# A change to a kernel

A Trainium2 kernel in Tile for eight cores. Each change is traced through the code before it is run; then its result is given, and at the end why.

## The inputs

From the reference program:

~~~python
kernel_name = 'mk_audio_tower_d1_tok_aud1d512_400009'
~~~

The reference program's inputs, by name, type and shape, before any split over the cores:

~~~text
x: bfloat16 [32, 160000]
L0_attn_W_Q: bfloat16 [8, 512, 64]
L0_attn_W_K: bfloat16 [8, 512, 64]
L0_attn_W_V: bfloat16 [8, 512, 64]
L0_attn_W_G: bfloat16 [512, 512]
L0_attn_W_O: bfloat16 [512, 512]
L0_attn_gn_weight: bfloat16 [512]
L0_attn_gn_bias: bfloat16 [512]
L0_ffn_W: bfloat16 [256, 512]
L0_ffn_B_param: bfloat16 [256, 512]
L0_ffn_attn_cos: bfloat16 [256, 512]
L0_ffn_attn_sin: bfloat16 [256, 512]
L0_ffn_proj_cos_w: bfloat16 [512, 256]
L0_ffn_proj_sin_w: bfloat16 [512, 256]
~~~

## The kernel

This version passes the check below.

~~~python
import math
from contextlib import ExitStack
import numpy as np
import ml_dtypes
from concourse import mybir
import concourse.bass as bass
BF = mybir.dt.bfloat16
F32 = mybir.dt.float32
I32 = mybir.dt.int32
I16 = mybir.dt.int16
ACT = mybir.ActivationFunctionType
ALU = mybir.AluOpType
AX = mybir.AxisListType.X
NB, S, D, H, DH, NN = 4, 313, 512, 8, 64, 256
P = 105
SP = 315
TP = 106
FC = np.array([0.0, 0.1532, 0.2637, 0.3713, 0.4763, 0.5776, 0.6745, 0.7654, 0.8473, 0.9168, 0.9685, 0.9965])
FS = np.array([0.1111, 0.2217, 0.3315, 0.4394, 0.5444, 0.646, 0.7424, 0.8305, 0.9064, 0.9641, 0.9959])
NE, NO = len(FC), len(FS)
NK = NE + NO
NJ = 16
XMAX = math.sqrt(511.0)
TURN = 65536.0
def input_shard_spec():
    r = ("core_a", "core_b", "hbm")
    return {
        "x": (r, None),
        "L0_ffn_W": (None, r),
        "L0_ffn_B_param": (None, r),
        "L0_ffn_attn_cos": (None, r),
        "L0_ffn_attn_sin": (None, r),
    }
def _interp():
    xs = XMAX * np.cos(np.linspace(0, np.pi / 2, 700))
    w = np.sin(np.linspace(0, np.pi / 2, 500))
    pts, mats = [], []
    for f, nodes, off in ((np.cos, FC, 0.0), (np.sin, FS, 0.5)):
        target = f(np.outer(xs, w))
        lw = np.linalg.lstsq(f(np.outer(xs, nodes)), target, rcond=None)[0]
        xj = (np.arange(NJ) + off) / (NJ - 0.5) * XMAX * 1.5
        b = f(np.outer(xj, w))
        c = np.linalg.solve(b @ b.T + (7e-5) ** 2 * len(w) * np.eye(NJ), b @ lw.T)
        pts.append(xj)
        mats.append(c)
    return pts, mats
def _consts():
    k = np.arange(D)[:, None].astype(np.float64)
    t = np.arange(D)[None, :].astype(np.float64)
    dct = np.cos(np.pi * (2.0 * t + 1.0) * k / (2.0 * D)) * np.sqrt(2.0 / D)
    dct[0] = np.sqrt(1.0 / D)
    sv = (np.arange(0, DH, 2) + 0.4 * DH) / (1.4 * DH)
    pos = np.arange(SP).astype(np.float64)
    scale = sv[None, :] ** (pos / 512.0)[:, None]
    inv = 1.0 / 10000.0 ** (np.arange(DH // 2) / (DH // 2))
    ang = pos[:, None] * inv[None, :]
    tabs = []
    for sc in (scale, 1.0 / scale):
        for fn in (np.cos, np.sin):
            tabs.append(np.tile((fn(ang) * sc).T, (4, 1)))
    xpos = np.stack(tabs, axis=1)
    gam = 1.0 - np.exp(np.linspace(math.log(1.0 / 32), math.log(1.0 / 512), H))
    dist = np.abs(np.arange(5 * P)[None, :] - 2 * P - np.arange(P)[:, None])
    dm = gam[None, :, None] ** dist[:, None]
    pts, mats = _interp()
    cm = np.zeros((32, NK))
    cm[:NJ, :NE] = mats[0]
    cm[NJ:, NE:] = mats[1]
    sc = np.concatenate(pts) / (2 * np.pi)
    ph = np.concatenate([np.full(NJ, 0.25), np.zeros(NJ)])
    fconst = np.concatenate([np.tile(cm, (4, 1)), np.tile(sc, 4)[:, None], np.tile(ph, 4)[:, None], 6.283185 * np.tile(ph, 4)[:, None], np.eye(128)], axis=1)
    bf = lambda a: np.ascontiguousarray(a).astype(ml_dtypes.bfloat16)
    return dict(
        dct=bf(dct.T),
        xpos=bf(xpos),
        dm=bf(dm),
        ident=bf(np.eye(128)),
        fconst=np.ascontiguousarray(fconst).astype(np.float32),
    )
def kernel(tc, ins, outs):
    nc = tc.nc
    V, A, G, T = nc.vector, nc.scalar, nc.gpsimd, nc.tensor
    out = outs[0]
    groups = [list(range(8))]
    cst = {k: nc.inline_tensor(v, name=k) for k, v in _consts().items()}
    MF = NK * 2 * 128
    wall = nc.dram_tensor("wall", [2, 8, 64, MF], BF)
    wdr = nc.dram_tensor("wdr", [128, 128], F32)
    gath = [[nc.dram_tensor("gath%d_%d" % (b, t), [P, 8, D], BF) for t in range(3)] for b in range(NB - 1)]
    left, right = ExitStack(), ExitStack()
    def pool(name, bufs, side="left"):
        return (left if side == "left" else right).enter_context(tc.sbuf_pool(name=name, bufs=bufs, side=side, reuse_waits="tile"))
    with left:
        keep, k2, small = pool("keep", 1), pool("k2", 2), pool("small", 4)
        wa, a2, a1, b2, b1 = pool("wa", 1, "right"), pool("a2", 2, "right"), pool("a1", 1, "right"), pool("b2", 2, "right"), pool("b1", 1, "right")
        psc = left.enter_context(tc.psum_pool(name="psc", bufs=2, reuse_waits="tile"))
        pg = left.enter_context(tc.psum_pool(name="pg", bufs=2, reuse_waits="tile"))
        pacc = left.enter_context(tc.psum_pool(name="pacc", bufs=4, reuse_waits="tile"))
        prep_stack = ExitStack()
        prep = prep_stack.enter_context(tc.sbuf_pool(name="prep", bufs=4))
        prep1 = prep_stack.enter_context(tc.sbuf_pool(name="prep1", bufs=1))
        early = [True]
        turn = {"g": 0, "sc": 0}
        def bank(shape, dt, name, kind="g"):
            own = pg if kind == "g" else psc
            turn[kind] += 1
            if early[0] and turn[kind] % 4 >= 2:
                return pacc.tile(shape, dt, name=name + "_e", tag="acc")
            return own.tile(shape, dt, name=name, tag=kind)
        def load_x(b):
            xn_ = a2.tile([P, 3, D], BF, name="xnat")
            G.memset(xn_[:, 2], 0.0)
            nc.sync.dma_start(out=xn_[:, 0:2], in_=ins["x"][b, 0:2 * P * D].rearrange("(t p d) -> p t d", p=P, d=D))
            nc.sync.dma_start(out=xn_[0:102, 2], in_=ins["x"][b, 2 * P * D:312 * D].rearrange("(p d) -> p d", d=D))
            nc.sync.dma_start(out=xn_[102:103, 2, 0:256], in_=ins["x"][b:b + 1, 312 * D:160000])
            return xn_
        def load_heads(nm):
            raw = prep.tile([128, H, 4, DH], BF, name="wraw", tag="wr", bufs=3)
            nc.sync.dma_start(out=raw[:].rearrange("p h a e -> p h (a e)"), in_=ins[nm][:, :, :].rearrange("h (p a) e -> p h (a e)", a=4))
            return raw
        nat = prep1.tile([128, 4, 2, 64], BF, name="nat")
        nats = ("L0_ffn_W", "L0_ffn_B_param", "L0_ffn_attn_cos", "L0_ffn_attn_sin")
        for i in range(4):
            nc.sync.dma_start(out=nat[:, i], in_=ins[nats[i]][:, :].rearrange("(j n) d -> n j d", j=2))
        ident = keep.tile([128, 128], BF, name="ident")
        nc.scalar.dma_start(out=ident[:], in_=cst["ident"][:, :])
        x0 = load_x(0)
        dct = wa.tile([128, 4, D], BF, name="dct")
        nc.scalar.dma_start(out=dct[:], in_=cst["dct"][:, :].rearrange("(p a) k -> p a k", a=4))
        fconst = keep.tile([128, NK + 3 + 128], F32, name="fconst")
        nc.scalar.dma_start(out=fconst[:], in_=cst["fconst"][:, :])
        identf = fconst[:, NK + 3:]
        qraw = load_heads("L0_attn_W_Q")
        kraw = load_heads("L0_attn_W_K")
        xpos = wa.tile([128, 4, SP], BF, name="xpos")
        nc.sync.dma_start(out=xpos[:], in_=cst["xpos"][:, :, :])
        wg = wa.tile([128, 4, D], BF, name="wg")
        dm = wa.tile([P, H, 5 * P], BF, name="dm")
        wo = wa.tile([128, 4, D], BF, name="wo")
        gnb = keep.tile([128, 2, 4], BF, name="gnb")
        pnat = prep1.tile([128, 2, 4, NN], BF, name="pnat")
        vraw_ = []
        def late_loads():
            vraw_.append(load_heads("L0_attn_W_V"))
            nc.sync.dma_start(out=wg[:], in_=ins["L0_attn_W_G"][:, :].rearrange("(p a) k -> p a k", a=4))
            nc.sync.dma_start(out=dm[:], in_=cst["dm"][:, :, :])
            nc.sync.dma_start(out=wo[:], in_=ins["L0_attn_W_O"][:, :].rearrange("(a p) k -> p a k", p=128))
            nc.sync.dma_start(out=gnb[:, 0], in_=ins["L0_attn_gn_weight"][:].rearrange("(a p) -> p a", p=128))
            nc.sync.dma_start(out=gnb[:, 1], in_=ins["L0_attn_gn_bias"][:].rearrange("(a p) -> p a", p=128))
            nc.sync.dma_start(out=pnat[:, 0], in_=ins["L0_ffn_proj_cos_w"][:, :].rearrange("(a p) n -> p a n", p=128))
            nc.sync.dma_start(out=pnat[:, 1], in_=ins["L0_ffn_proj_sin_w"][:, :].rearrange("(a p) n -> p a n", p=128))
        wv = wa.tile([128, 4, H, DH], BF, name="wv")
        wq = wa.tile([128, 4, 2, 2, 4, 32], BF, name="wq")
        wk = wa.tile([128, 4, 2, 2, 4, 32], BF, name="wk")
        gn = keep.tile([128, 2, 4], F32, name="gn")
        pbufs = [wa.tile([P, 3, SP], BF, name="pb%d" % i) for i in range(4)]
        projT = keep.tile([128, 4, D], BF, name="projT")
        bias = keep.tile([128, 4], F32, name="bias")
        ones = keep.tile([128, 1], BF, name="ones")
        s = keep.tile([128, 4, SP], BF, name="s")
        def prepare_weights():
            for raw, dst in ((qraw, wq), (kraw, wk)):
                for a in range(4):
                    for e in range(2):
                        G.tensor_copy(dst[:, a, e], raw[:, :, a].rearrange("p (g h) (i e) -> p g h i e", g=2, e=2)[:, :, :, :, e])
            for pb in pbufs:
                G.memset(pb[:, :, S:SP], 0.0)
            V.memset(ones[:], 1.0)
            V.memset(s[:, :, S:SP], 0.0)
        def prepare_wv():
            vraw = vraw_[0]
            vr = vraw[:].rearrange("p h a e -> p (h a) e")
            vm = small.tile([128, 32], F32, name="vm")
            V.reduce_sum(vm[:], vr, axis=AX)
            V.tensor_scalar(vm[:], vm[:], 1.0 / DH, None, ALU.mult)
            for a in range(4):
                G.tensor_tensor(wv[:, a], vraw[:, :, a], vm[:].rearrange("p (h a) -> p a h", a=4)[:, a].unsqueeze(2).to_broadcast([128, H, DH]), ALU.subtract)
        ph_e, ph_s = [], []
        dep = mybir.DependencyInfo(mybir.DependencyClass.NoSync, mybir.DependencyReason.DATA)
        def after(inst, others):
            for o in others:
                tc.add_manual_dep(inst.ins, o.ins.name, dep, reason="activation table phase")
            return inst
        def new_phase():
            ph_e.append([])
            ph_s.append([])
        def in_e(inst):
            if len(ph_s) > 1:
                after(inst, ph_s[-2])
            ph_e[-1].append(inst)
        def in_s(inst):
            after(inst, ph_e[-1])
            ph_s[-1].append(inst)
        def rstd_of(var, shape):
            n = shape[1]
            ve = small.tile(shape, F32, name="ve%d" % n)
            V.tensor_scalar(ve[:], var, 1e-5, None, ALU.add)
            r = small.tile(shape, F32, name="rs%d" % n)
            V.tensor_scalar(r[:].bitcast(I32), ve[:].bitcast(I32), -0.5, 1597463007.0, ALU.mult, ALU.add)
            q = small.tile(shape, F32, name="rq%d" % n)
            for _ in range(3):
                V.tensor_tensor(q[:], r[:], r[:], ALU.mult)
                V.scalar_tensor_tensor(q[:], q[:], -0.5, ve[:], ALU.mult, ALU.mult)
                V.scalar_tensor_tensor(r[:], q[:], 1.5, r[:], ALU.add, ALU.mult)
            return r
        def transposed(dst, src):
            for j in range(2):
                ps = bank([128, 2, 3, TP], BF, name="tp")
                for a in range(2):
                    for t in range(3):
                        T.transpose(ps[:, a, t, 0:P], src[:, t].rearrange("s (p a) -> s a p", a=4)[:, 2 * j + a], ident[:P, :P])
                A.activation(dst[:, 2 * j:2 * j + 2].rearrange("p a (t q) -> p a t q", t=3), ps[:, :, :, 0:P], ACT.Copy)
                yield 0.35, 1.2 * j, 1.0
        def layernorm_stats(src, tag):
            mv = small.tile([P, 3, 2], F32, name="mv" + tag)
            for t in range(3):
                st = small.tile([P, 6], F32, name="st" + tag)
                V.bn_stats(st[:], src[:, t])
                V.bn_aggr(mv[:, t], st[:])
            r = rstd_of(mv[:, :, 1], [P, 3])
            return mv, r
        def front(b, xn_, res):
            xT = a1.tile([128, 4, SP], BF, name="xT")
            yield from transposed(xT, xn_)
            h = b2.tile([P, 3, D], F32, name="h")
            for t in range(3):
                ps = bank([128, D], F32, name="mm")
                for a in range(4):
                    T.matmul(ps[:P], lhsT=xT[:, a, t * P:(t + 1) * P], rhs=dct[:, a], start=a == 0, stop=a == 3)
                A.activation(h[:, t], ps[:P], ACT.Copy)
                if t < 2:
                    yield 1.05, 0.0, 0.9
            mv, r = layernorm_stats(h, "1")
            xln = a1.tile([P, 3, D], BF, name="xln")
            for t in range(3):
                V.tensor_scalar(xln[:, t], h[:, t], mv[:, t, 0:1], r[:, t:t + 1], ALU.subtract, ALU.mult)
            yield 1.05, 8.0, 0.9
            yield None
            xnT = a1.tile([128, 4, SP], BF, name="xnT")
            yield from transposed(xnT, xln)
            qk = []
            for wi, w in enumerate((wq, wk)):
                raw = a1.tile([128, 2, 2, SP], BF, name="qkraw")
                for e in range(2):
                    for g in range(2):
                        ps = bank([128, D], F32, name="mm")
                        for a in range(4):
                            T.matmul(ps[:, :SP], lhsT=w[:, a, e, g].rearrange("p h i -> p (h i)"), rhs=xnT[:, a], start=a == 0, stop=a == 3)
                        A.activation(raw[:, e, g], ps[:, :SP], ACT.Copy)
                        yield 0.65, 0.0, 0.7
                pc = a1.tile([128, 2, 2, SP], BF, name="pc")
                pq = a1.tile([128, 2, 2, SP], BF, name="pq")
                flat = lambda ap: ap.rearrange("p e g s -> p (e g) s")
                V.tensor_tensor(flat(pc[:]), flat(raw[:]), xpos[:, 2 * wi].unsqueeze(1).to_broadcast([128, 4, SP]), ALU.mult)
                V.tensor_tensor(flat(pq[:]), flat(raw[:]), xpos[:, 2 * wi + 1].unsqueeze(1).to_broadcast([128, 4, SP]), ALU.mult)
                dst = a2.tile([128, 2, 2, SP], BF, name="qk%d" % wi)
                E = G if wi else V
                E.tensor_tensor(dst[:, 0], pc[:, 0], pq[:, 1], ALU.subtract)
                E.tensor_tensor(dst[:, 1], pc[:, 1], pq[:, 0], ALU.add)
                qk.append(dst)
            yield None
            v = b2.tile([P, 3, H, DH], BF, name="v")
            for t in range(3):
                ps = bank([128, D], F32, name="mm")
                for a in range(4):
                    T.matmul(ps[:P], lhsT=xnT[:, a, t * P:(t + 1) * P], rhs=wv[:, a].rearrange("p h e -> p (h e)"), start=a == 0, stop=a == 3)
                A.activation(v[:, t].rearrange("p h e -> p (h e)"), ps[:P], ACT.Copy)
                yield 1.05, 0.0, 0.9
            res += [h, qk[0], qk[1], v, xnT]
        def swish(xnT, sw):
            for m in range(4):
                ps = bank([128, D], F32, name="mm")
                for a in range(4):
                    T.matmul(ps[:, :SP], lhsT=wg[:, a, m * 128:(m + 1) * 128], rhs=xnT[:, a], start=a == 0, stop=a == 3)
                th = b1.tile([128, SP], F32, name="th")
                in_e(A.activation(th[:], ps[:, :SP], ACT.Tanh, scale=0.5))
                V.scalar_tensor_tensor(sw[:, m], th[:], 1.0, ps[:, :SP], ALU.add, ALU.mult)
                yield 0.65, 0.0, 1.0
        def scores(pr, q, k, sm):
            g, hh0 = pr // 2, 2 * (pr % 2)
            nm = small.tile([P, 2, 3], F32, name="nm")
            for t in range(3):
                pss = [bank([128, D], F32, name="sc", kind="sc") for _ in range(2)]
                for e in range(2):
                    for j in range(2):
                        r0 = 32 * (hh0 + j)
                        T.matmul(pss[j][:P, :S], lhsT=q[r0:r0 + 32, e, g, t * P:(t + 1) * P], rhs=k[r0:r0 + 32, e, g, 0:S], start=e == 0, stop=e == 1)
                for j in range(2):
                    hd = 2 * pr + j
                    V.reduce_max(nm[:, j, t:t + 1], pss[j][:P, :S], axis=AX, negate=True)
                    in_e(A.activation(pbufs[hd % 4][:, t, 0:S], pss[j][:P, :S], ACT.Exp, bias=nm[:, j, t:t + 1], accum_out=sm[:, t, hd:hd + 1]))
                yield 0.8, -1.0, 0.0
        def pv(pr, v, yu):
            ptds = []
            for hd in (2 * pr, 2 * pr + 1):
                pb = pbufs[hd % 4]
                pt = bank([P, 3, 3, TP], BF, name="pt")
                for tt in range(3):
                    for t in range(3):
                        T.transpose(pt[:, 2 - tt, t, 0:P], pb[:, t, tt * P:(tt + 1) * P], ident[:P, :P])
                ptd = a2.tile([P, 3, SP], BF, name="ptd")
                d0 = dm[:, hd, 0:P]
                win = bass.AP(d0.tensor, d0.offset, [d0.ap[0], [P, 3], [P, 3], [1, P]])
                V.tensor_tensor(ptd[:].rearrange("p a (t q) -> p a t q", t=3), pt[:, :, :, 0:P], win, ALU.mult)
                ptds.append(ptd)
                yield 0.5, 1.3 * (hd % 2), 1.5
            yp = bank([128, 3, 2, DH], F32, name="yp")
            for j, hd in enumerate((2 * pr, 2 * pr + 1)):
                for t in range(3):
                    for tt in range(3):
                        T.matmul(yp[:P, t, j], lhsT=ptds[j][:, 2 - tt, t * P:(t + 1) * P], rhs=v[:, tt, hd], start=tt == 0, stop=tt == 2)
            V.tensor_copy(yu[:, :, 2 * pr:2 * pr + 2], yp[:P])
            yield 1.0, 0.0, 0.9
        def tail(h, yu, sm, sw, x2T, h2a):
            yuf = yu[:].rearrange("p t h e -> p (t h) e")
            smf = sm[:].rearrange("p t h -> p (t h)")
            ri = small.tile([P, 24], F32, name="ri")
            V.reciprocal(ri[:], smf)
            sq = b1.tile([P, 24, DH], BF, name="sq")
            V.tensor_tensor(sq[:], yuf, yuf, ALU.mult)
            va = small.tile([P, 24], F32, name="va")
            V.reduce_sum(va[:], sq[:], axis=AX)
            V.tensor_tensor(va[:], va[:], ri[:], ALU.mult)
            V.scalar_tensor_tensor(va[:], va[:], 1.0 / DH, ri[:], ALU.mult, ALU.mult)
            rg = rstd_of(va[:], [P, 24])
            V.tensor_tensor(rg[:], rg[:], ri[:], ALU.mult)
            yn = b1.tile([P, 3, D], BF, name="yn")
            G.tensor_tensor(yn[:].rearrange("p t (h e) -> p (t h) e", h=H), yuf, rg[:].unsqueeze(2).to_broadcast([P, 24, DH]), ALU.mult)
            yield 0.0, 11.0, 0.0
            zT = b1.tile([128, 4, SP], BF, name="zT")
            for j in range(2):
                ps = bank([128, 2, 3, TP], BF, name="tp")
                for a in range(2):
                    for t in range(3):
                        T.transpose(ps[:, a, t, 0:P], yn[:, t, (2 * j + a) * 128:(2 * j + a + 1) * 128], ident[:P, :P])
                    m = 2 * j + a
                    A.activation(zT[:, m].rearrange("p (t q) -> p t q", t=3), ps[:, a, :, 0:P], ACT.Identity, scale=gn[:, 0, m:m + 1], bias=gn[:, 1, m:m + 1])
                yield 0.35, 0.0, 1.6
            V.tensor_tensor(zT[:], zT[:], sw[:], ALU.mult)
            yield 0.0, 2.5, 0.0
            for t in range(3):
                ps = bank([128, D], F32, name="mm")
                for a in range(4):
                    T.matmul(ps[:P], lhsT=zT[:, a, t * P:(t + 1) * P], rhs=wo[:, a], start=a == 0, stop=a == 3)
                V.tensor_tensor(h[:, t], ps[:P], h[:, t], ALU.add)
                yield 1.05, 0.0, 1.0
            mv, r = layernorm_stats(h, "2")
            A.activation(h2a[:], h[:], ACT.Copy)
            for t in range(3):
                V.tensor_scalar(h[:, t], h[:, t], mv[:, t, 0:1], r[:, t:t + 1], ALU.subtract, ALU.mult)
            yield 0.0, 7.5, 0.0
            for a in range(4):
                ps = bank([128, D], F32, name="mm")
                for t in range(3):
                    T.transpose(ps[:, t * P:(t + 1) * P], h[:, t, a * 128:(a + 1) * 128], identf[:P, :P])
                A.activation(x2T[:, a], ps[:, :SP], ACT.Copy)
                yield 0.7, 0.0, 0.8
        def tables():
            mine = prep1.tile([128, NK, 2, 128], BF, name="mine")
            nt = nat[:].rearrange("p i j d -> p i (j d)")
            w0 = prep1.tile([128, 128], F32, name="w0")
            V.scalar_tensor_tensor(w0[:], nt[:, 0], -1.0, nt[:, 0], ALU.mult, ALU.max)
            V.tensor_scalar(w0[:], w0[:], 1.0, None, ALU.add)
            V.reciprocal(w0[:], w0[:])
            nc.sync.dma_start(out=wdr[:, :], in_=w0[:])
            trig = prep1.tile([128, 2, 128], F32, name="trig")
            for i, ph in enumerate((0.25, 0.0)):
                y = prep1.tile([128, 128], F32, name="by%d" % i)
                V.tensor_scalar(y[:], nt[:, 1], 1.0 / (2 * math.pi), ph, ALU.mult, ALU.add)
                yi = prep1.tile([128, 128], I32, name="byi%d" % i)
                V.tensor_copy(yi[:], y[:])
                V.tensor_tensor(y[:], y[:], yi[:], ALU.subtract)
                in_s(A.activation(trig[:, i], y[:], ACT.Sin, scale=6.283185))
            oms = []
            for c in range(4):
                om = prep.tile([128, 8, 128], F32, name="om")
                omf = om[:].rearrange("p c d -> p (c d)")
                src = wdr[:, :].rearrange("(g c n) d -> c g (n d)", g=4, c=4)[c]
                for g in range(4):
                    nc.sync.dma_start(out=omf[32 * g:32 * g + 32], in_=src[g:g + 1].to_broadcast([32, 1024]))
                oi = prep1.tile([128, 1024], I32, name="oi")
                V.tensor_scalar(oi[:], omf, fconst[:, NK:NK + 1], fconst[:, NK + 1:NK + 2], ALU.mult, ALU.add)
                V.scalar_tensor_tensor(omf, omf, fconst[:, NK:NK + 1], oi[:], ALU.mult, ALU.subtract)
                in_s(A.activation(omf, omf, ACT.Sin, scale=6.283185, bias=fconst[:, NK + 2:NK + 3]))
                oms.append(om)
            yield
            ab = prep1.tile([128, 4, 128], F32, name="ab")
            V.tensor_tensor(ab[:, 0], nt[:, 2], trig[:, 0], ALU.mult)
            V.tensor_tensor(ab[:, 1], nt[:, 3], trig[:, 1], ALU.mult)
            V.scalar_tensor_tensor(ab[:, 2], nt[:, 2], -1.0, trig[:, 1], ALU.mult, ALU.mult)
            V.tensor_tensor(ab[:, 3], nt[:, 3], trig[:, 0], ALU.mult)
            abT = prep1.tile([128, 4, 128], F32, name="abT")
            ps = bank([128, 4, 128], F32, name="ps_ab")
            for q in range(4):
                T.transpose(ps[:, q], ab[:, q], identf)
            V.tensor_copy(abT[:], ps[:])
            for c in range(4):
                om = oms[c]
                for g in range(4):
                    ps = bank([128, 8, NK], F32, name="ps_l")
                    for n in range(8):
                        T.matmul(ps[:, n], lhsT=om[32 * g:32 * g + 32, n], rhs=fconst[32 * g:32 * g + 32, 0:NK], start=True, stop=True)
                    n0 = 32 * g + 8 * c
                    for (k0, k1, q) in ((0, NE, 0), (NE, NK, 2)):
                        kn = k1 - k0
                        V.tensor_tensor(
                            mine[:, k0:k1, :, n0:n0 + 8],
                            ps[:, :, k0:k1].rearrange("p n k -> p k n").unsqueeze(2).to_broadcast([128, kn, 2, 8]),
                            abT[:, q:q + 2, n0:n0 + 8].unsqueeze(1).to_broadcast([128, kn, 2, 8]),
                            ALU.mult)
                if c == 1:
                    yield
            with tc.collective(replica_groups=groups, shared_outs=[wall[:, :, :, :]], sems=1) as cc:
                (recv,) = cc.sems
                inc = cc.remote_dma_broadcast_einops(wall[:, :, :, :], mine[:].rearrange("p k o n -> p (k o n)"), remote_sem=recv, repeat="R (j d) f -> S j R d f", sizes={"j": 2})
                cc.wait_inc(recv, inc, acquire=[wall[:, :, :, :]])
            V.tensor_scalar(gn[:], gnb[:], 0.5, None, ALU.mult)
            for o in range(2):
                for hf in range(2):
                    ps = bank([128, 4, 128], BF, name="ps_pr")
                    for a in range(4):
                        T.transpose(ps[:, a], pnat[:, o, a, hf * 128:(hf + 1) * 128], ident[:])
                    V.tensor_copy(projT[:, o * 2 + hf].rearrange("p (a d) -> p a d", a=4), ps[:])
        def wtile(k, src_pool):
            t = src_pool.tile([128, 2, 4, 256], BF, name="wk%d" % k if src_pool is not wf_[0] else "wk")
            nc.sync.dma_start(out=t[:].rearrange("p j g f -> p (j g) f"), in_=wall[:, :, :, k * 256:(k + 1) * 256].rearrange("j r d f -> (j r d) f").rearrange("(x p) f -> p x f", p=128))
            return t
        wf_ = []
        class Ffn:
            def __init__(self, b, x2T, h2a, tiles, wres, gdst):
                self.b, self.x2T, self.h2a, self.tiles, self.wres, self.gdst = b, x2T, h2a, tiles, wres, gdst
                self.q0 = tiles[0] * P
                q1 = min((tiles[-1] + 1) * P, SP)
                self.n, self.nr = q1 - self.q0, min(q1, S) - self.q0
                self.kf, self.units, self.ready, self.acc = 1, 0, {}, None
                self.f, self.w = {}, {}
            def outstanding(self):
                return self.kf - 1 - self.units // 4
            def feat(self, now):
                k, n, q0 = self.kf, self.n, self.q0
                wf, ff, ev = wf_
                fr, ph = (FC[k], 0.25) if k < NE else (FS[k - NE], 0.0)
                u = ff.tile([128, 4, n], I32, name="u", tag="u", bufs=2)
                V.tensor_scalar(u[:], self.x2T[:, :, q0:q0 + n], float(fr / (2 * math.pi) * TURN), ph * TURN, ALU.mult, ALU.add)
                f = ff.tile([128, 4, n], BF, name="f", tag="f")
                in_s(A.activation(f[:].rearrange("p g s -> p (g s)"), u[:].rearrange("p g s -> p (g s)").bitcast(I16)[:, ::2], ACT.Sin, scale=6.283185 / TURN))
                self.f[k], self.ready[k] = f, now
                self.kf += 1
            def unit(self):
                k, g = self.units // 4 + 1, self.units % 4
                if self.acc is None:
                    if self.b == 0:
                        t0 = wtile(0, wf_[0])
                        bps = bank([128, 4, 4], F32, name="bps")
                        for m in range(4):
                            for gg in range(4):
                                T.matmul(bps[:, m, 0:1], lhsT=t0[:, m % 2, gg, 128 * (m // 2):128 * (m // 2) + 128], rhs=ones[:], start=gg == 0, stop=gg == 3)
                        V.tensor_copy(bias[:], bps[:, :, 0])
                    self.acc = [pacc.tile([128, D], F32, name="acc", tag="acc") for m in range(4)]
                if g == 0:
                    self.wt = self.wres[k] if self.wres else wtile(k, wf_[0])
                for m in range(4):
                    T.matmul(self.acc[m][:, :self.nr], lhsT=self.wt[:, m % 2, g, 128 * (m // 2):128 * (m // 2) + 128], rhs=self.f[k][:, g, :self.nr], start=(k == 1 and g == 0), stop=(k == NK - 1 and g == 3))
                self.units += 1
            def finish(self):
                wf, ff, ev = wf_
                b, acc, q0, nr, tiles, gdst, h2a = self.b, self.acc, self.q0, self.nr, self.tiles, self.gdst, self.h2a
                for m in range(4):
                    if m % 2:
                        A.activation(s[:, m, q0:q0 + nr], acc[m][:, :nr], ACT.Identity, bias=bias[:, m:m + 1])
                    else:
                        V.tensor_scalar(s[:, m, q0:q0 + nr], acc[m][:, :nr], bias[:, m:m + 1], None, ALU.add)
                with tc.collective(replica_groups=groups, shared_outs=[gdst[t][:, :, :] for t in tiles], sems=len(tiles)) as cc:
                    for i, t in enumerate(tiles):
                        ps = bank([128, D], F32, name="po")
                        for m in range(4):
                            T.matmul(ps[:P], lhsT=s[:, m, t * P:(t + 1) * P], rhs=projT[:, m], start=m == 0, stop=m == 3)
                        si = ev.tile([P, D], F32, name="si", bufs=2)
                        in_s(A.activation(si[:], ps[:P], ACT.Silu))
                        ot = ev.tile([P, D], BF, name="ot%d" % t)
                        V.tensor_tensor(ot[:], si[:], h2a[:, t], ALU.add)
                        inc = cc.remote_dma_broadcast_einops(gdst[t][:, :, :], ot[:], remote_sem=cc.sems[i], repeat="R p f -> S p R f")
                        cc.wait_inc(cc.sems[i], inc, acquire=[gdst[t][:, :, :]])
                for t in tiles:
                    rows = P if t < 2 else S - 2 * P
                    nc.sync.dma_start(out=out.rearrange("(r c) s d -> c s r d", c=NB)[b, t * P:t * P + rows], in_=gdst[t][:rows])
        ffq = []
        clock = {"pe": 0.0, "act": 0.0}
        banks = [0.0] * 2
        KT = (NK - 1) * 4
        def drain(it, stop=False):
            for y in it:
                if y is None and stop:
                    return
        def chunk(it):
            for y in it:
                if y is None:
                    return
                yield y
        def chain(*its):
            for it in its:
                yield from it
        def fill(keep_k):
            if not ffq:
                return False
            F = ffq[0]
            if F.units + 4 * keep_k >= KT or F.units // 4 + 1 >= F.kf or F.ready[F.units // 4 + 1] > clock["pe"]:
                return False
            F.unit()
            clock["pe"] += 0.65 * F.nr / S
            if F.units == KT:
                F.finish()
                ffq.pop(0)
                clock["pe"] += 4.0
            return True
        def feats(depth):
            if ffq:
                F = ffq[0]
                while F.kf < NK and F.outstanding() < depth:
                    clock["act"] = max(clock["act"], clock["pe"] + 0.9) + 1.2
                    F.feat(clock["act"] + 0.3)
        def run(scoring, streams, keep_k):
            live = [[scoring, 0.0, True]] + [[x, 0.0, False] for x in streams]
            clock["act"] = max(clock["act"], clock["pe"]) + 1.3
            open_s = False
            while live:
                if not open_s and not any(x[2] for x in live):
                    open_s = True
                    clock["act"] += 1.3
                if open_s:
                    feats(7)
                best = None
                for x in live:
                    if max(x[1], 0.0 if x[2] else banks[0]) <= clock["pe"]:
                        best = x
                        break
                if best is None:
                    if fill(keep_k):
                        continue
                    best = min(live, key=lambda x: max(x[1], 0.0 if x[2] else banks[0]))
                    clock["pe"] = max(clock["pe"], best[1], 0.0 if best[2] else banks[0])
                try:
                    cost, delay, evac = next(best[0])
                except StopIteration:
                    live.remove(best)
                    continue
                clock["pe"] += cost
                if delay < 0:
                    clock["act"] = max(clock["act"], clock["pe"] + 0.6) + 1.05
                    best[1] = clock["act"] + 0.1
                else:
                    best[1] = clock["pe"] + delay
                if evac:
                    banks.pop(0)
                    banks.append(clock["pe"] + evac)
                    clock["act"] += 0.3
            feats(7)
        new_phase()
        cur, nxt = [], []
        fg = front(0, x0, cur)
        drain(fg, True)
        prepare_weights()
        tg = tables()
        drain(tg, True)
        drain(fg, True)
        late_loads()
        drain(tg)
        prepare_wv()
        drain(fg)
        prev = None
        with tc.manual_schedule(engines={mybir.EngineType.PE}):
            for b in range(NB):
                h, q, k, v, xnT = cur
                nxt = []
                sm = small.tile([P, 3, H], F32, name="sm")
                sw = None
                for pr in range(4):
                    new_phase()
                    if b == 1 and pr == 1:
                        early[0] = False
                    sc = scores(pr, q, k, sm)
                    if pr == 0:
                        st = [chain(pv(3, prev[0], prev[1]), tail(*prev[2]))] if prev else []
                        run(sc, st, 0)
                        if prev:
                            while ffq:
                                feats(7)
                                clock["pe"] += 0.0 if fill(0) else 0.2
                            ffq.append(Ffn(b - 1, prev[2][4], prev[2][5], [0, 1, 2], None, gath[b - 1]))
                        fg = front(b + 1, load_x(b + 1), nxt) if b + 1 < NB else iter(())
                        yu = b1.tile([P, 3, H, DH], BF, name="yu")
                    else:
                        if pr == 1:
                            sw = b1.tile([128, 4, SP], BF, name="sw")
                            sc = chain(swish(xnT, sw), sc)
                        run(sc, [pv(pr - 1, v, yu), chunk(fg)], 7)
                    if b == 0 and pr == 1:
                        prep_stack.close()
                        wf_ += [pool("wf", 4), pool("ff", 8), pool("ev", 1)]
                x2T = k2.tile([128, 4, SP], F32, name="x2T")
                h2a = k2.tile([P, 3, D], BF, name="h2a")
                prev = (v, yu, (h, yu, sm, sw, x2T, h2a))
                cur = nxt
            new_phase()
            run(iter(()), [chain(pv(3, prev[0], prev[1]), tail(*prev[2]))], 0)
            right.close()
            res = pool("res", 1, "right")
            wres = [None] + [wtile(k, res) for k in range(1, NK)]
            every = [res.tile([P, 8, D], BF, name="every%d" % t) for t in range(3)]
            for tiles in ([0, 1], [2]):
                ffq.append(Ffn(NB - 1, x2T, h2a, tiles, wres, every))
            while ffq:
                feats(7)
                clock["pe"] += 0.0 if fill(0) else 0.2
        right.close()
~~~

## The check

Each version is built for the chip and then run in the instruction-level simulator with its race detector on. The run must end, and the outputs must be finite and agree with the reference within bounds. A version can fail by a data race, a semaphore race, a deadlock, NaN or inf, wrong values, a read of memory that it has not written, or a refusal by the build. The simulator fills memory that was never written with NaN and refuses most reads of bytes that still belong to an earlier tile. Tile gives a tile its slot at its first write; tiles of one tag take their slots in the order in which the code first writes them, while other ready work may be reordered; a deadlock over slots is found when the kernel is built. The race detector takes semaphore waits and drains, with what follows from them, as order. Queue order serves between TensorE's matmuls and transposes, except in the row-tile case below; on another engine it does not order a compute instruction's write after an earlier compute instruction's read, whatever the distance. It also counts as data races, when nothing orders them, two engines on one PSUM bank and 32-partition quadrant, reads included; two matmuls from different row tiles of one tiling mode into one bank and quadrant; and two Pool instructions in which different Q7 cores both read or both write the same 16 partitions, the cores being counted from each operand's start partition. A wait on an engine's compute instruction covers its earlier compute instructions. Most reads of SBUF or PSUM bytes last written under another tensor's name are refused, padding included.

## Change 1, to the kernel above

~~~diff
--- before.py
+++ after.py
@@ -171,7 +171,7 @@
             vraw = vraw_[0]
             vr = vraw[:].rearrange("p h a e -> p (h a) e")
             vm = small.tile([128, 32], F32, name="vm")
-            V.reduce_sum(vm[:], vr, axis=AX)
+            after(V.reduce_sum(vm[:], vr, axis=AX), early_ln)
             V.tensor_scalar(vm[:], vm[:], 1.0 / DH, None, ALU.mult)
             for a in range(4):
                 G.tensor_tensor(wv[:, a], vraw[:, :, a], vm[:].rearrange("p (h a) -> p a h", a=4)[:, a].unsqueeze(2).to_broadcast([128, H, DH]), ALU.subtract)
@@ -219,6 +219,7 @@
                 V.bn_aggr(mv[:, t], st[:])
             r = rstd_of(mv[:, :, 1], [P, 3])
             return mv, r
+        early_ln = []
         def front(b, xn_, res):
             xT = a1.tile([128, 4, SP], BF, name="xT")
             yield from transposed(xT, xn_)
@@ -233,7 +234,9 @@
             mv, r = layernorm_stats(h, "1")
             xln = a1.tile([P, 3, D], BF, name="xln")
             for t in range(3):
-                V.tensor_scalar(xln[:, t], h[:, t], mv[:, t, 0:1], r[:, t:t + 1], ALU.subtract, ALU.mult)
+                xi = V.tensor_scalar(xln[:, t], h[:, t], mv[:, t, 0:1], r[:, t:t + 1], ALU.subtract, ALU.mult)
+            if b == 0:
+                early_ln.append(xi)
             yield 1.05, 8.0, 0.9
             yield None
             xnT = a1.tile([128, 4, SP], BF, name="xnT")
@@ -254,7 +257,7 @@
                 V.tensor_tensor(flat(pc[:]), flat(raw[:]), xpos[:, 2 * wi].unsqueeze(1).to_broadcast([128, 4, SP]), ALU.mult)
                 V.tensor_tensor(flat(pq[:]), flat(raw[:]), xpos[:, 2 * wi + 1].unsqueeze(1).to_broadcast([128, 4, SP]), ALU.mult)
                 dst = a2.tile([128, 2, 2, SP], BF, name="qk%d" % wi)
-                E = G if wi else V
+                E = G if wi and b else V
                 E.tensor_tensor(dst[:, 0], pc[:, 0], pq[:, 1], ALU.subtract)
                 E.tensor_tensor(dst[:, 1], pc[:, 1], pq[:, 0], ALU.add)
                 qk.append(dst)
@@ -378,12 +381,12 @@
                 src = wdr[:, :].rearrange("(g c n) d -> c g (n d)", g=4, c=4)[c]
                 for g in range(4):
                     nc.sync.dma_start(out=omf[32 * g:32 * g + 32], in_=src[g:g + 1].to_broadcast([32, 1024]))
-                oi = prep1.tile([128, 1024], I32, name="oi")
+                oi = prep1.tile([128, 1024], I32, name="oi", bufs=2)
                 V.tensor_scalar(oi[:], omf, fconst[:, NK:NK + 1], fconst[:, NK + 1:NK + 2], ALU.mult, ALU.add)
-                V.scalar_tensor_tensor(omf, omf, fconst[:, NK:NK + 1], oi[:], ALU.mult, ALU.subtract)
+                last_om = V.scalar_tensor_tensor(omf, omf, fconst[:, NK:NK + 1], oi[:], ALU.mult, ALU.subtract)
                 in_s(A.activation(omf, omf, ACT.Sin, scale=6.283185, bias=fconst[:, NK + 2:NK + 3]))
                 oms.append(om)
-            yield
+            yield None
             ab = prep1.tile([128, 4, 128], F32, name="ab")
             V.tensor_tensor(ab[:, 0], nt[:, 2], trig[:, 0], ALU.mult)
             V.tensor_tensor(ab[:, 1], nt[:, 3], trig[:, 1], ALU.mult)
@@ -393,7 +396,8 @@
             ps = bank([128, 4, 128], F32, name="ps_ab")
             for q in range(4):
                 T.transpose(ps[:, q], ab[:, q], identf)
-            V.tensor_copy(abT[:], ps[:])
+            after(V.tensor_copy(abT[:], ps[:]), [last_om])
+            yield 0.7
             for c in range(4):
                 om = oms[c]
                 for g in range(4):
@@ -408,13 +412,13 @@
                             ps[:, :, k0:k1].rearrange("p n k -> p k n").unsqueeze(2).to_broadcast([128, kn, 2, 8]),
                             abT[:, q:q + 2, n0:n0 + 8].unsqueeze(1).to_broadcast([128, kn, 2, 8]),
                             ALU.mult)
-                if c == 1:
-                    yield
+                    yield 1.8
             with tc.collective(replica_groups=groups, shared_outs=[wall[:, :, :, :]], sems=1) as cc:
                 (recv,) = cc.sems
                 inc = cc.remote_dma_broadcast_einops(wall[:, :, :, :], mine[:].rearrange("p k o n -> p (k o n)"), remote_sem=recv, repeat="R (j d) f -> S j R d f", sizes={"j": 2})
                 cc.wait_inc(recv, inc, acquire=[wall[:, :, :, :]])
             V.tensor_scalar(gn[:], gnb[:], 0.5, None, ALU.mult)
+            yield 0.0
             for o in range(2):
                 for hf in range(2):
                     ps = bank([128, 4, 128], BF, name="ps_pr")
@@ -502,7 +506,9 @@
                 yield from it
         def fill(keep_k):
             if not ffq:
-                return False
+                cost = next(tg, None)
+                clock["pe"] += cost or 0.0
+                return cost is not None
             F = ffq[0]
             if F.units + 4 * keep_k >= KT or F.units // 4 + 1 >= F.kf or F.ready[F.units // 4 + 1] > clock["pe"]:
                 return False
@@ -514,16 +520,27 @@
                 clock["pe"] += 4.0
             return True
         def feats(depth):
-            if ffq:
-                F = ffq[0]
-                while F.kf < NK and F.outstanding() < depth:
+            for F in ffq[:2]:
+                depth -= F.outstanding()
+            for F in ffq[:2]:
+                while F.kf < NK and depth > 0:
+                    depth -= 1
                     clock["act"] = max(clock["act"], clock["pe"] + 0.9) + 1.2
                     F.feat(clock["act"] + 0.3)
-        def run(scoring, streams, keep_k):
-            live = [[scoring, 0.0, True]] + [[x, 0.0, False] for x in streams]
+        def flush(F):
+            while F in ffq:
+                feats(7)
+                clock["pe"] += 0.0 if fill(0) else 0.2
+        carried = []
+        def run(scoring, streams, keep_k, carry=False):
+            live = [[scoring, 0.0, True]] + carried + [[x, 0.0, False] for x in streams]
+            carried.clear()
             clock["act"] = max(clock["act"], clock["pe"]) + 1.3
             open_s = False
             while live:
+                if carry and len(live) == 1 and not live[0][2]:
+                    carried.append(live[0])
+                    break
                 if not open_s and not any(x[2] for x in live):
                     open_s = True
                     clock["act"] += 1.3
@@ -564,10 +581,16 @@
         drain(tg, True)
         drain(fg, True)
         late_loads()
-        drain(tg)
         prepare_wv()
         drain(fg)
         prev = None
+        ffs = []
+        def start_ffn(b, args):
+            ffs.append(Ffn(b, args[4], args[5], [0, 1, 2], None, gath[b]))
+            ffq.append(ffs[-1])
+            early[0] = False
+            return
+            yield
         with tc.manual_schedule(engines={mybir.EngineType.PE}):
             for b in range(NB):
                 h, q, k, v, xnT = cur
@@ -576,25 +599,22 @@
                 sw = None
                 for pr in range(4):
                     new_phase()
-                    if b == 1 and pr == 1:
-                        early[0] = False
                     sc = scores(pr, q, k, sm)
                     if pr == 0:
-                        st = [chain(pv(3, prev[0], prev[1]), tail(*prev[2]))] if prev else []
-                        run(sc, st, 0)
-                        if prev:
-                            while ffq:
-                                feats(7)
-                                clock["pe"] += 0.0 if fill(0) else 0.2
-                            ffq.append(Ffn(b - 1, prev[2][4], prev[2][5], [0, 1, 2], None, gath[b - 1]))
+                        if len(ffs) > 1:
+                            flush(ffs[-2])
+                        run(sc, [chain(pv(3, prev[0], prev[1]), tail(*prev[2]), start_ffn(b - 1, prev[2]))] if prev else [], 0, carry=True)
                         fg = front(b + 1, load_x(b + 1), nxt) if b + 1 < NB else iter(())
-                        yu = b1.tile([P, 3, H, DH], BF, name="yu")
+                        yu = None
                     else:
                         if pr == 1:
+                            yu = b1.tile([P, 3, H, DH], BF, name="yu")
                             sw = b1.tile([128, 4, SP], BF, name="sw")
-                            sc = chain(swish(xnT, sw), sc)
-                        run(sc, [pv(pr - 1, v, yu), chunk(fg)], 7)
+                        swg = [swish(xnT, sw)] if pr == 1 else []
+                        run(chain(*swg, sc), [pv(pr - 1, v, yu), chunk(fg)], 0)
                     if b == 0 and pr == 1:
+                        while fill(0):
+                            pass
                         prep_stack.close()
                         wf_ += [pool("wf", 4), pool("ff", 8), pool("ev", 1)]
                 x2T = k2.tile([128, 4, SP], F32, name="x2T")
@@ -602,6 +622,7 @@
                 prev = (v, yu, (h, yu, sm, sw, x2T, h2a))
                 cur = nxt
             new_phase()
+            flush(ffs[-2])
             run(iter(()), [chain(pv(3, prev[0], prev[1]), tail(*prev[2]))], 0)
             right.close()
             res = pool("res", 1, "right")
~~~

### Trace

1. The diff, in order.
   - `prepare_wv`: `after(...)` puts the first reduce behind `early_ln`.
   - `front`: records `xi`; batch 0's second `dst` moves from G to V.
   - `tables`: `oi` gets `bufs=2`, `last_om` is kept, an edge is added on the `abT` copy, and yields now carry costs.
   - `fill`: draws from `tg` when `ffq` is empty.
   - `feats`: spreads over two queue entries; `flush` is new.
   - `run`: gains `carry` and the list `carried`.
   - Main loop: `drain(tg)` is removed, `start_ffn` is added, `early[0] = False` moves into it, and batch b-1's tail may be carried from pr 0 into pr 1. `yu` is requested at pr 1, and `swish` stays in front of `sc`.
   - Before the last tail: `flush(ffs[-2])`.

2. Names and edges. Is `early_ln` filled when `prepare_wv` runs? `drain(fg, True)` has run twice by then, past `early_ln.append(xi)`, so it holds one instruction. `last_om` is set on the last trip of `for c in range(4)` before the `abT` copy. All edges point from earlier to later instructions on V, so they form no cycle among themselves. The G to V move is two SBUF tensor_tensor operations, legal on V. Closed.

3. `tables` as a generator. The first `drain(tg, True)` stops at `yield None`, with all four `om` tiles traced. The rest comes from `next(tg, None)` in `fill`; `cost is not None` lets `yield 0.0` count as progress. At b == 0, pr == 1 the loop `while fill(0): pass` exhausts `tg` before `prep_stack.close()`. So `mine`, `abT` and `pnat` are finished in program order, and `projT`, `gn` and `wall` are written before the first Ffn. `oi` grows by 4096 bytes per partition in prep1.

4. `feats` and `flush`. `flush(ffs[-2])` runs once `len(ffs) > 1`. At b = 1, pr 0, `ffs` is empty and nothing is flushed. Before the last tail three entries normally exist, and `ffs[-2]` is batch 1. Each `while F in ffq` ends since `fill` advances or the clock moves by 0.2. No endless Python loop is seen.

5. The carry at b = 1, pr 0, with PE clock counted from 0 and both entries of `banks` old.
   - `act` = 1.3. Scores step 1: pe 0.8, act 2.45, next at 2.55.
   - Stream `pv(3)`: pe 1.3, then 1.8, next at 3.1.
   - Scores step 2: pe 3.35, next at 5.1. `yp`: pe 4.35.
   - Tail's first part yields `0.0, 11.0, 0.0`: the tail is next due at 15.35.
   - Scores step 3: pe 5.9, next at 7.65. `ffq` is empty and `tg` is exhausted, so `fill` returns False; scoring ends at pe 7.65.
   - Now `len(live) == 1 and not live[0][2]` holds, and the tail goes into `carried`.
   At that point tail(0) has traced `yn`, but none of the `zT` transposes, and not `V.tensor_tensor(zT[:], zT[:], sw[:], ALU.mult)`.

6. What pr 1 of b = 1 emits first. `live` begins with `chain(*swg, sc)`, marked True, so the bank model does not hold it back. `swish` yields a delay of 0.0 and stands first, so its four steps run back to back: pe 7.65 to 10.25. The carried tail is not due until 15.35. Hence on PE, under `manual_schedule`, four `wg` matmul groups of batch 1 precede tail(0)'s transposes.

7. Does the new `sw` collide with the old one? `sw = b1.tile(...)` and `b1 = pool("b1", 1, "right")`: one slot. Batch 0's `sw` is still to be read by tail(0). Batch 1's first write is `V.scalar_tensor_tensor(sw[:, m], th[:], 1.0, ps[:, :SP], ...)`, which must wait until the old tile is released, that is, after tail(0)'s multiply. That multiply needs `zT` from `A.activation`, which needs the PE transposes of `yn`. V is free to run the old multiply first, so the wait alone is not yet a cycle. The question is whether PE can reach those transposes.

8. Banks held by `swish`. Each step takes `bank([128, D], F32, name="mm")`, kind g, and its `ps` is read by the blocked V instruction. `th` also has one slot and is read by the same blocked instruction, so later Tanh operations stall too. None of the four `ps` tiles can be released. `early[0]` is still True, because `start_ffn` stands behind the tail in the same chain. With `turn[kind] % 4 >= 2`, four consecutive turns hold each residue once: two tiles in `pg` (bufs=2, now full) and two in `pacc` (bufs=4).

9. g tiles that PE meets before the tail. Batch 1's scores step 1 brings pe to 11.05. `banks` is [10.6, 11.25], so `pv(0)` runs `pt` at 11.55 and the second `pt` at 12.05. Scores step 2 starts at 12.8 and ends at 13.6. `yp` is due at 13.35 and `banks[0]` is 13.05, so it runs to 14.6. `banks[0]` is then 13.55, and `chunk(fg)` emits the first `tp` of front(2), reaching 14.95. That is four more g turns, still before 15.35. Four consecutive turns again contain residues 0 and 1, so two of them ask `pg` for tag g. The first such tile cannot get a slot: both belong to `swish` tiles of step 8.

10. The ring closes. PE stands, in its manual order, at a write into a `pg` tile; that waits for a `swish` `ps` to be released; that waits for the V write into the new `sw`; that waits for the old `sw`; its last reader waits for `zT`; `zT` waits for transposes that come later on PE. The Trainium skill gives PE's MATMULs program order, so the chip would not skip ahead either. Could the starting `banks` or the turn phase save it? The argument uses all four residues, so the phase does not matter; small shifts in `banks` move times by tenths and still leave a `pg` turn among the first three (`pt`, `pt`, `yp`), since any three consecutive residues include 0 or 1.

11. `yu`, for comparison. The old `yu` is read by `sq` and `yn`, which need only `pv(3)`, already emitted on PE. Moving it to pr 1 is sound. The move shows the overlap reaching `b1`, while `sw` keeps its single slot. The batch 1 slot wait is met before any second Ffn overlap matters.

12. Weighing. The `early_ln`, table and flush changes hold by the lines traced. The carried tail puts batch 1's `swish` before the last reader of batch 0's `sw` on a fixed PE order, and the held `pg` slots turn that into a cycle on every schedule. Since a deadlock over slots is found when the kernel is built, the forecast is that the build reports a deadlock.

Verdict before the run: it deadlocks (chance of passing: 8 in 100).

### Result

The version deadlocked.

~~~text
concourse.bass_interp.DeadlockException: Deadlock detected!
Tile th_1243 (needed by I-1244, InstActivation from kernel.py::279) is waiting for a slot of tag 'th' (without tag= or offset=, a tile's tag is its name) of pool 'b1' (bufs=1); all of that tag's slots are held by th_1235.
Tile sw_1229 (needed by I-1237, InstTensorScalarPtr from kernel.py::280) is waiting for a slot of tag 'sw' (without tag= or offset=, a tile's tag is its name) of pool 'b1' (bufs=1); all of that tag's slots are held by sw_514.
Tile yp_1307 (needed by I-1308, InstMatmult from kernel.py::314) is waiting for a slot of tag 'g' of pool 'pg' (bufs=2); all of that tag's slots are held by mm_1246, mm_1254.
Tile wk_1796 (needed by I-1797, InstDMACopy from kernel.py::430) is waiting for a slot of tag 'wk' (without tag= or offset=, a tile's tag is its name) of pool 'wf' (bufs=4); all of that tag's slots are held by wk_1550, wk_1574, wk_1629, wk_1721.
If the tiles on a line above must be live at the same time, raise bufs= for their tag or give some of them another tag.
Core 0, ins I-1245, InstTensorScalarPtr from kernel.py::280 deadlocked waiting for instruction I-1244, InstActivation from kernel.py::279 to complete in instruction I-1245
Core 0, ins I-1252, InstActivation from kernel.py::279 deadlocked waiting for instruction I-1244, InstActivation from kernel.py::279 to start in instruction I-1252
Core 0, ins I-1253, InstTensorScalarPtr from kernel.py::280 deadlocked waiting for instruction I-1252, InstActivation from kernel.py::279 to complete in instruction I-1253
Core 0, ins I-1260, InstActivation from kernel.py::279 deadlocked waiting for instruction I-1252, InstActivation from kernel.py::279 to start in instruction I-1260
Core 0, ins I-1309, InstMatmult from kernel.py::314 deadlocked waiting for instruction I-1308, InstMatmult from kernel.py::314 to start in instruction I-1309
[cut]
~~~

## Trying a fix

Steps 5 to 10 found it: `sw_1229` waits on `sw_514`, `mm_1246` and `mm_1254` fill `pg`, and `yp_1307` stops PE. The same slip threatens `h`: batch b+1 needs batch b-1's slot. Both writers must follow the carried tail; a gate serves both without more SBUF.

~~~diff
--- before.py
+++ after.py
@@ -592,4 +592,8 @@
             return
             yield
+        def behind(it, b):
+            while len(ffs) < b:
+                yield 0.0, 0.5, 0.0
+            yield from it
         with tc.manual_schedule(engines={mybir.EngineType.PE}):
             for b in range(NB):
@@ -611,6 +615,6 @@
                             yu = b1.tile([P, 3, H, DH], BF, name="yu")
                             sw = b1.tile([128, 4, SP], BF, name="sw")
-                        swg = [swish(xnT, sw)] if pr == 1 else []
-                        run(chain(*swg, sc), [pv(pr - 1, v, yu), chunk(fg)], 0)
+                        swg = [behind(swish(xnT, sw), b)] if pr == 1 else []
+                        run(chain(sc, *swg), [pv(pr - 1, v, yu), behind(chunk(fg), b)], 0)
                     if b == 0 and pr == 1:
                         while fill(0):
~~~

`start_ffn` appends to `ffs` only after the tail, so `swish` and the next `front` follow the last readers of the old `sw` and `h` on PE. Scores and `pv(0)` still overlap the tail. Each waiting step moves its due time by 0.5, so the Python loop ends. No space is added. A second fault in the deferred tables or in the two-entry feature queue, hidden so far, is the main remaining risk. Chance of passing: 75 in 100.

The patched version passed the check.

The pass confirms that this ring is gone; the wait for `h` was not tested alone, and the patched version was not run on a chip. The patch cures the fault but adds more order than needed: `swish` now waits for the whole tail, past the old `sw`'s last read, and gives up that overlap, as does `front`. "Both writers must follow the carried tail" is too strong: a further slot for `sw` and `h` could serve instead if SBUF has room for it.

## Why change 1 failed

A tile takes its slot at its first write, and a one-slot tag cannot be rewritten before the old tile's last reader has run; the check's description gives the first half and the build's slot report shows the second. `manual_schedule` fixes the order on PE, so a read that depends on later PE work cannot come forward. Before the change, `run` finished the tail at pr 0, before any `swish` of the next batch was issued.

On a chip. The build stops while the instructions are being ordered, so no program exists and nothing reaches a chip.

The trace in hindsight. The forecast reached the real cause, and steps 5 to 10 decided it. From the start that step 5 assumes (old banks, and an `act` clock not ahead of PE), the clock and bank values agree with the code; that start itself was not derived. The residues 2, 3, 0 for `pt`, `pt`, `yp` fit the tile at which the build stopped.

Two things were left out. The wait for a `wk` slot was not traced. Neither was `h`: its two slots in `b2` are held by batches b-1 and b while `front(b + 1)` can ask for a third. No run showed that wait by itself. Step 11's claim that moving `yu` is sound is not contradicted: the patched version keeps its one slot and passed.

To carry over. When a change lets one batch's tail run on past the start of the next batch, list every tile that the tail still reads and count the slots of its tag, with more than one slot too if a front runs a batch ahead. Then check whether the next first write that needs an occupied slot, and the PSUM slots stalled behind it, precede that read in the fixed PE order.
